# A change to a kernel

A Trainium2 kernel in raw Bass. Each change is traced through the code before it is run; then its result is given, and at the end why.

## The inputs

From the reference program:

~~~python
kernel_name = 'mk_xattn_ffn_d2_seqx_r4_88db03'
~~~

The reference program's inputs, by name, type and shape:

~~~text
x: float32 [8, 512, 256]
ctx_1024: float32 [8, 512, 256]
mask_BxS2_bf1: bool [8, 512]
L0_xattn_Wq: float32 [256, 256]
L0_xattn_bq: float32 [256]
L0_xattn_Wk: float32 [256, 256]
L0_xattn_bk: float32 [256]
L0_xattn_Wv: float32 [256, 256]
L0_xattn_bv: float32 [256]
L0_xattn_Wo: float32 [256, 256]
L0_xattn_bo: float32 [256]
L0_ffn_gate_w: float32 [16, 256]
L0_ffn_e_bias: float32 [16]
L0_ffn_gate_proj: float32 [16, 128, 256]
L0_ffn_up_proj: float32 [16, 128, 256]
L0_ffn_down_proj: float32 [16, 256, 128]
L0_ffn_shared_gate_w: float32 [128, 256]
L0_ffn_shared_up_w: float32 [128, 256]
L0_ffn_shared_down_w: float32 [256, 128]
L1_xattn_gm: float32 [256]
L1_xattn_bm: float32 [256]
L1_xattn_gl: float32 [256]
L1_xattn_bl: float32 [256]
L1_xattn_Wq: float32 [256, 1024]
L1_xattn_Wk: float32 [256, 1024]
L1_xattn_Wv: float32 [256, 1024]
L1_xattn_Wo: float32 [1024, 256]
L1_ffn_gate_w: float32 [8, 256]
L1_ffn_w_gate: float32 [8, 256, 352]
L1_ffn_w_up: float32 [8, 256, 352]
L1_ffn_w_down: float32 [8, 352, 256]
L1_ffn_sw_gate: float32 [256, 704]
L1_ffn_sw_up: float32 [256, 704]
L1_ffn_sw_down: float32 [704, 256]
~~~

## The kernel

This version passes the check below. Parts that the changes do not touch are left out, as marked.

~~~python
from contextlib import ExitStack
import concourse.bass as bass
from concourse import mybir
P = 128
B, S, D = 8, 512, 256
TPB = S // P
NT = B * TPB
DC = D // P
EPS = 1e-5
H0 = 16
HD0 = D // H0
STRIDE = 16
KPH = S // STRIDE
SCALE0 = HD0 ** -0.5
E0, G0, I0 = 16, 4, 128
PG0 = E0 // G0
TOPG0, TOPK0 = 2, 4
N0 = E0 + 1
H1, HD1 = 16, 64
INNER = H1 * HD1
KEYS = 2 * S
NKT = KEYS // P
SCALE1 = HD1 ** -0.5
NPAIR = H1 // 2
NQUAD = H1 // 4
MASKED = 1.0e30
# ... lines 27 to 30 left out
ROUTE_SCALE = 2.5
# ... lines 32 to 34 left out
ALU = mybir.AluOpType
ACT = mybir.ActivationFunctionType
AX = mybir.AxisListType
HI, LO = 0, 1
PASSES = [(LO, HI), (HI, LO), (HI, HI)]
class Counted:
    def __init__(self, sem, base=0):
        self.sem, self.base, self.n = sem, base, 0
    def done(self, instruction, by=1):
        instruction.then_inc(self.sem, by)
        self.n += by
        return self.base + self.n
    def now(self):
        return self.base + self.n
def scope(nc, ctx):
    def sb(name, shape, dt=F32):
        return ctx.enter_context(nc.sbuf_tensor(name, shape, dt))
    def ps(name, shape, dt=F32):
        return ctx.enter_context(nc.psum_tensor(name, shape, dt))
    def sem(name):
        return ctx.enter_context(nc.semaphore(name))
    return sb, ps, sem
def ln_sems(sem, tag):
    return {n: sem(f"{tag}_{n}") for n in ("stats", "cleared", "moments", "var", "sd", "rstd", "xhat")}
LN_STATS, LN_ONE = TPB, 1
# ... lines 60 to 75 left out
def ln_scalar(act, s, n, ve):
    act.wait_ge(s["var"], n + 1)
    act.activation(ve[:, :], ve[:, :], ACT.Sqrt).then_inc(s["sd"], 1)
def layer0_attention(nc, io, res, ident):
    with ExitStack() as ctx:
        sb, ps, sem = scope(nc, ctx)
        xT = sb("a_xT", [P, DC, B * S])
        cT = sb("a_cT", [P, DC, B * S])
        with ExitStack() as inner:
# ... lines 85 to 98 left out
            with nc.Block() as block:
                @block.sync
                def _(sp):
                    with sp.Fori(0, B // 2) as i:
                        for k in range(2):
                            b = 2 * i + k
                            sp.wait_ge(x_out, b + 1)
                            sp.dma_start(res[:, bass.ds(b * TPB, TPB), :],
                                         io["x"][bass.ds(b, 1)].rearrange("b (t p) d -> p (b t) d", p=P)
                                         ).then_inc(x_in[k], 16)
                @block.gpsimd
                def _(pool):
                    with pool.Fori(0, B // 2) as i:
                        for k in range(2):
                            b = 2 * i + k
                            pool.wait_ge(c_out, b + 1)
                            for t in range(TPB):
                                hpt = P // KPH
                                pool.dma_start(cin[:, k, t, :],
                                               io["ctx"][bass.ds(b, 1)].rearrange(
                                                   "b (j h) d -> (b h) j d", h=STRIDE)[t * hpt:(t + 1) * hpt]
                                               ).then_inc(c_in[k], 16)
                @block.vector
                def _(dve):
                    for k in range(2):
                        dve.memset(ahead[:, k:k + 1], 0.0).then_inc(x_out, 1)
                    with dve.Fori(0, B // 2) as i:
                        for k in range(2):
                            b = 2 * i + k
                            dve.wait_ge(x_in[k], 16 * i + 16)
                            ln_vector(dve, ls, b, lambda t: res[:, bass.ds(b * TPB + t, 1), :].rearrange(
                                "p a d -> p (a d)"), st, mv, ve, rs, lambda t: xh[:, k, t, :])
                            dve.wait_ge(x_turned, b + 1)
                            dve.tensor_copy(xT[:, :, bass.ds(b * S, S)], px[k][:, :, :]).then_inc(x_out, 1)
                @block.scalar
                def _(act):
                    for k in range(2):
                        act.copy(ahead[:, 2 + k:3 + k], ident[:, 0:1]).then_inc(c_out, 1)
                    with act.Fori(0, B // 2) as i:
                        for k in range(2):
                            b = 2 * i + k
                            ln_scalar(act, ls, b, ve)
                            act.wait_ge(c_turned, b + 1)
                            act.copy(cT[:, :, bass.ds(b * S, S)], pc[k][:, :, :]).then_inc(c_out, 1)
                @block.tensor
                def _(pe):
# ... lines 145 to 161 left out
        with ExitStack() as inner:
# ... lines 163 to 167 left out
            KT = sb2("a_KT", [P, DC, S // 2])
            VT = sb2("a_VT", [P, DC, S // 2])
            QT = sb2("a_QT", [P, DC, S])
# ... lines 171 to 173 left out
            PT = sb2("a_PT", [P, 4, S])
            OT = sb2("a_OT", [P, DC, S])
# ... lines 176 to 190 left out
            with nc.Block() as block:
                @block.sync
                def _(sp):
                    for n in "qkvo":
                        sp.dma_start(w[n][:, :, :], io[f"w{n}0"]).then_inc(w_in, 16)
                    for n in "qkv":
                        sp.dma_start(bias[n][:, :], io[f"b{n}0"]).then_inc(w_in, 16)
                    sp.dma_start(bo[:, :], io["bo0"].partition_broadcast(P)).then_inc(w_in, 16)
                @block.gpsimd
                def _(pool):
                    for k, (free, n) in enumerate(((v_ready, 2), (o_ready, 2), (y_added, 2), (p_ready, 1),
                                                   (shifted, 1), (s_done, 1), (vk_turned, 1), (pv_done, 1))):
                        pool.memset(ahead[:, k:k + 1], 0.0).then_inc(free, n)
                    pool.memset(own[:, :], 1.0).then_inc(own_ready, 1)
                    pool.wait_ge(own_ready, 1)
                    v = own[:, :].rearrange("p (h j) -> p h j", j=KPH)
                    pool.affine_select(out=v, in_=v, compare_op=ALU.is_ge, fill=0.0, base=0,
                                       pattern=[[-HD0, H0 // 2], [0, KPH]], channel_multiplier=1).then_inc(own_ready, 1)
                    pool.wait_ge(own_ready, 2)
                    pool.affine_select(out=v, in_=v, compare_op=ALU.is_ge, fill=0.0, base=HD0 - 1,
                                       pattern=[[HD0, H0 // 2], [0, KPH]], channel_multiplier=-1).then_inc(own_ready, 1)
                @block.tensor
                def _(pe):
                    pe.wait_ge(w_in, 128)
                    with pe.Fori(0, B) as b:
                        pe.wait_ge(v_ready, b * 2 + 2)
# ... lines 217 to 236 left out
                        def scores(qt):
                            if qt == 0:
                                pe.wait_ge(k_ready, b * 2 + 2)
                                pe.wait_ge(q_ready, b * 2 + 2)
                                pe.wait_ge(y_added, b * 2 + 2)
                            else:
                                pe.wait_ge(shifted, b * TPB + qt)
                            for c in range(DC):
                                last = pe.matmul(pS[:, qt % 2, c * 256:(c + 1) * 256],
                                                 QT[:, c, qt * P:(qt + 1) * P], KT[:, c, :], start=True, stop=True)
                            last.then_inc(s_done, 1)
# ... lines 248 to 277 left out
                def _(dve):
                    dve.wait_ge(w_in, 128)
                    dve.wait_ge(own_ready, 3)
                    with dve.Fori(0, B) as b:
# ... lines 282 to 298 left out
                            def heads(a):
                                return a.rearrange("p (h j) -> p h j", j=KPH)
                            def each(a):
                                return a.rearrange("p (h o) -> p h o", o=1).to_broadcast([P, H0, KPH])
# ... lines 303 to 333 left out
                def _(act):
                    with act.Fori(0, B) as b:
                        act.wait_ge(vk_turned, b + 2)
                        act.wait_ge(pv_done, 2 * b + 1)
                        act.copy(Vk[:, :, :].rearrange("p a d -> p (a d)"), pT[:, 0, :]).then_inc(vk_ready, 1)
                        for qt in range(TPB):
                            n = b * TPB + qt + 1
# ... lines 341 to 346 left out
def moe_routes(nc, io, res, ident, XH, Wt, tag, E, route):
    with ExitStack() as ctx:
        sb, ps, sem = scope(nc, ctx)
# ... lines 350 to 352 left out
        st = sb(f"{tag}_st", [P, TPB, 6])
# ... lines 354 to 363 left out
        with nc.Block() as block:
            @block.sync
            def _(sp):
                sp.dma_start(gate[:, :, :], io[f"{tag}_gate"]).then_inc(gate_in, 16)
                r["sync"](sp)
            @block.vector
            def _(dve):
                with dve.Fori(0, B // 2) as i:
                    for k in range(2):
                        b = 2 * i + k
                        ln_vector(dve, ls, b, lambda t: res[:, bass.ds(b * TPB + t, 1), :].rearrange(
                            "p a d -> p (a d)"), st, mv, ve, rs, lambda t: xh[:, k, t, :])
                        dve.wait_ge(x_copied, b + 3)
                        dve.tensor_copy(XH[:, HI, :, bass.ds(b * S, S)], xs[:, k, :, :]).then_inc(hi_done, 1)
                r["vector"](dve)
            @block.gpsimd
            def _(pool):
                for k in range(2):
                    pool.memset(ahead[:, k:k + 1], 0.0).then_inc(lo_done, 1)
                with pool.Fori(0, B // 2) as i:
                    for k in range(2):
                        b = 2 * i + k
                        pool.wait_ge(hi_done, b + 1)
                        for c in range(DC):
                            ins = pool.tensor_tensor(XH[:, LO, c, bass.ds(b * S, S)], xs[:, k, c, :],
                                                     XH[:, HI, c, bass.ds(b * S, S)].bitcast(F32), ALU.subtract)
                        ins.then_inc(lo_done, 1)
                r["gpsimd"](pool)
            @block.scalar
            def _(act):
                for k in range(2):
                    act.copy(ahead[:, 2 + k:3 + k], ident[:, 0:1]).then_inc(x_copied, 1)
                with act.Fori(0, B // 2) as i:
                    for k in range(2):
                        b = 2 * i + k
                        ln_scalar(act, ls, b, ve)
                        act.wait_ge(turned, b + 1)
                        act.wait_ge(lo_done, b + 1)
                        act.wait_ge(logits_done, b + 1)
                        act.copy(xs[:, k, :, :], px[k][:, :, :]).then_inc(x_copied, 1)
                r["scalar"](act)
            @block.tensor
# ... lines 406 to 427 left out
def over(a, n, axis):
    if axis == "last":
        return a.rearrange("p (m o) -> p m o", o=1).to_broadcast([P, a.shape[1], n])
    return a.rearrange("p (o m) -> p o m", o=1).to_broadcast([P, n, a.shape[1]])
# ... lines 432 to 466 left out
def make_before(pool, before, E, s):
    pool.memset(before[:, :, :], 1.0).then_inc(s, 1)
    pool.wait_ge(s, 1)
    pool.affine_select(out=before[:, :, :], in_=before[:, :, :], compare_op=ALU.is_ge, fill=0.0, base=-1,
                       pattern=[[1, E], [-1, E]], channel_multiplier=0).then_inc(s, 1)
# ... lines 472 to 478 left out
    before = sb(f"{tag}_before", [P, E0, E0])
    bias_in, before_done, scored, steps = (sem(f"{tag}_{n}") for n in ("bias_in", "before_done", "scored", "steps"))
    def sync(sp):
        sp.dma_start(ebias[:, :], io["ebias"].partition_broadcast(P)).then_inc(bias_in, 16)
    def gpsimd(pool):
        make_before(pool, before, E0, before_done)
    def scalar(act):
        act.wait_ge(logits_done, B + 2)
        act.activation(sg[:, :], pl[:, :, :].rearrange("p t e -> p (t e)"), ACT.Sigmoid).then_inc(scored, 1)
# ... lines 488 to 509 left out
def moe_experts(nc, io, res, ident, XH, Wt, tag, NX, F):
    fch = [(f, min(P, F - f)) for f in range(0, F, P)]
    NF = len(fch)
    UPE = B * NF
    GU = 2 * DC * F
    whole = F // P
    nsplit = 2 if F % P else 1
    AHEAD = 2
    with ExitStack() as ctx:
        sb, ps, sem = scope(nc, ctx)
# ... lines 520 to 533 left out
        NW = 1 + nsplit
        LOADS = 2 + (nsplit - 1)
        def gu_view(w, g, k):
            return w[(g * DC + k) * F:(g * DC + k + 1) * F]
        def pieces(e2):
            k = e2 % 2
            yield Wgu[k][:, :, :], raw_gu[:, :], P
            if whole:
                yield (Wd[k][:, :, 0:whole, :].rearrange("p a f d -> p a (f d)"),
                       raw_d[:, 0:whole, :].rearrange("p f d -> p (f d)"), P)
            if F % P:
                yield Wd[k][0:F % P, :, whole, :], raw_d[0:F % P, whole, :], F % P
        def segments():
            tail = NX % 2 or 2
            return (NX - tail) // 2, tail
        loops, tail = segments()
        def for_units(eng, emit):
            with eng.Fori(0, loops) as i:
                for j in range(2):
                    for u in range(UPE):
                        emit(2 * i + j, j, u, False)
            for j in range(tail):
                for u in range(UPE):
                    emit(NX - tail + j, j, u, j == tail - 1 and u == UPE - 1)
        with nc.Block() as block:
            @block.sync
            def _(sp):
                def load(e, first=False):
                    if not first:
                        sp.wait_ge(w_lo, NW * e)
                    sp.dma_start(raw_gu[:, :], io[f"{tag}_gu"][bass.ds(e, 1)].rearrange("a p n -> (a p) n")
                                 ).then_inc(raw_in, 16)
                    if whole:
                        sp.dma_start(raw_d[:, 0:whole, :], io[f"{tag}_d"][bass.ds(e, 1), 0:whole * P].rearrange(
                            "a (f p) d -> p (a f) d", p=P)).then_inc(raw_in, 16)
                    if F % P:
                        sp.dma_start(raw_d[0:F % P, whole:whole + 1, :], io[f"{tag}_d"][
                            bass.ds(e, 1), whole * P:F].rearrange("a p d -> p a d")).then_inc(raw_in, 16)
                load(0, True)
                with sp.Fori(1, NX) as e:
                    load(e)
            def next_pair(e, j, u):
                return (e + 1, (j + 1) % 2, 0) if u == UPE - 1 else (e, j, u + 1)
            @block.tensor
            def _(pe):
                def gate_up(e, j, u):
                    n, f = divmod(u, NF)
                    f0, fw = fch[f]
                    U = e * UPE + u
# ... lines 583 to 594 left out
                def down(e, j, u):
                    n, f = divmod(u, NF)
                    f0, fw = fch[f]
                    U = e * UPE + u
# ... lines 599 to 613 left out
                def emit(e, j, u, last):
                    if not last:
                        gate_up(*next_pair(e, j, u))
                    down(e, j, u)
                for_units(pe, emit)
            @block.scalar
            def _(act):
                def split(e, j):
                    act.wait_ge(raw_in, 16 * LOADS * (e + 1))
                    act.wait_ge(d_done, e * UPE - UPE + AHEAD if not isinstance(e, int) or e > 1 else AHEAD)
                    for out, raw, rows in pieces(j):
                        act.copy(out[:, HI, :], raw).then_inc(w_hi, 1)
                split(0, 0)
                def emit(e, j, u, last):
                    n, f = divmod(u, NF)
                    fw = fch[f][1]
                    U = e * UPE + u
                    act.wait_ge(gu_done, U + 1)
                    act.wait_ge(mult_done, U + 1)
                    act.activation(sl[0:fw, u % 2, :], pG[u % 2][0:fw, :], ACT.Silu).then_inc(silu_done, 1)
                    act.wait_ge(mult_done, U + 1 + AHEAD)
                    act.wait_ge(d_done, U + 1)
                    act.copy(hs[0:fw, u % 2, HI, :], hf[0:fw, u % 2, :]).then_inc(hi_done, 1)
                    if u == 1 and not (isinstance(e, int) and e == NX - 1):
                        split(e + 1, (j + 1) % 2)
                for_units(act, emit)
            @block.gpsimd
            def _(pool):
                for k in range(AHEAD):
                    pool.memset(ahead[:, k:k + 1], 0.0).then_inc(lo_done, 1)
                def split(e, j):
                    for m, (out, raw, rows) in enumerate(pieces(j)):
                        pool.wait_ge(w_hi, NW * e + m + 1)
                        pool.tensor_tensor(out[:, LO, :], raw, out[:, HI, :].bitcast(F32), ALU.subtract
                                           ).then_inc(w_lo, 1)
                split(0, 0)
                def emit(e, j, u, last):
                    n, f = divmod(u, NF)
                    fw = fch[f][1]
                    U = e * UPE + u
                    pool.wait_ge(hi_done, U + 1)
                    pool.tensor_tensor(hs[0:fw, u % 2, LO, :], hf[0:fw, u % 2, :],
                                       hs[0:fw, u % 2, HI, :].bitcast(F32), ALU.subtract).then_inc(lo_done, 1)
                    if u == 1 and not (isinstance(e, int) and e == NX - 1):
                        split(e + 1, (j + 1) % 2)
                for_units(pool, emit)
            @block.vector
            def _(dve):
# ... lines 662 to 665 left out
                def mult(e, j, u):
                    n, f = divmod(u, NF)
                    fw = fch[f][1]
                    U = e * UPE + u
                    dve.wait_ge(silu_done, U + 1)
                    dve.wait_ge(lo_done, U + 1)
                    dve.tensor_tensor(hf[0:fw, u % 2, :], sl[0:fw, u % 2, :], pU[u % 2][0:fw, :], ALU.mult
                                      ).then_inc(mult_done, 1)
                def add(e, n):
                    dve.wait_ge(d_done, e * UPE + NF * (n + 1) + AHEAD)
                    dve.wait_ge(added, TPB * (e * B + n) + 2 * TPB)
                    for t in range(TPB):
                        tile = n * TPB + t
                        dve.scalar_tensor_tensor(res[:, tile, :], pY[n % 2][:, t, :], Wt[:, tile, bass.ds(e, 1)],
                                                 res[:, tile, :], ALU.mult, ALU.add).then_inc(added, 1)
                mult(0, 0, 0)
                def emit(e, j, u, last):
                    if not last:
                        mult(*next_pair(e, j, u))
                    if u % NF == NF - 1:
                        add(e, u // NF)
                for_units(dve, emit)
def layer0_ffn(nc, io, res, ident):
    with ExitStack() as ctx:
        sb, ps, sem = scope(nc, ctx)
        Wt = sb("m0_Wt", [P, NT, N0])
        XH = sb("m0_XH", [P, 2, DC, B * S], F32R)
        moe_routes(nc, io, res, ident, XH, Wt, "m0", E0, route0)
        moe_experts(nc, io, res, ident, XH, Wt, "e0", N0, I0)
# ... lines 695 to 698 left out
    before = sb(f"{tag}_before", [P, E1, E1])
    before_done, shifted, exp_done, steps = (sem(f"{tag}_{n}") for n in ("before_done", "shifted", "exp_done", "steps"))
    def sync(sp):
        pass
    def gpsimd(pool):
        make_before(pool, before, E1, before_done)
    def scalar(act):
        act.wait_ge(shifted, 1)
        act.activation(lg[:, :], lg[:, :], ACT.Exp).then_inc(exp_done, 1)
# ... lines 708 to 725 left out
def layer1_ffn(nc, io, res, ident):
    with ExitStack() as ctx:
        sb, ps, sem = scope(nc, ctx)
        Wt = sb("m1_Wt", [P, NT, N1])
        XH = sb("m1_XH", [P, 2, DC, B * S], F32R)
        moe_routes(nc, io, res, ident, XH, Wt, "m1", E1, route1)
        moe_experts(nc, io, res, ident, XH, Wt, "e1", N1, F1)
def layer1_keys_in(nc, io, res, ident, kv, wsp, mb):
    with ExitStack() as ctx:
        sb, ps, sem = scope(nc, ctx)
# ... lines 736 to 757 left out
        with nc.Block() as block:
# ... lines 759 to 779 left out
            def _(pool):
# ... lines 781 to 786 left out
                pool.wait_ge(m_ready, 2)
                pool.dma_start(mb, mrow[:, :].bitcast(F32)).then_inc(m_out, 16)
                pool.wait_ge(w_in, 48)
                for q in range(NQUAD):
                    pool.wait_ge(wq_hi, q + 1)
# ... lines 792 to 801 left out
            def _(act):
                for m, n in enumerate("kvq"):
                    act.dma_start(wr[:, m, :, :], io[f"w{n}1"]).then_inc(w_in, 16)
                with act.Fori(0, B) as b:
                    ln_scalar(act, lsc, b, vev[0])
                    ln_scalar(act, lsl, 2 * b, vev[1])
                    ln_scalar(act, lsl, 2 * b + 1, vev[1])
                    for m in range(2):
                        act.wait_ge(y_done, DC * (2 * b + m + 1) + 2 * DC)
                        act.wait_ge(kv_out[m], 16 * b + 16)
                        act.copy(ys[:, m, HI, :, :], yf[:, m, :, :]).then_inc(y_hi, 1)
                act.wait_ge(w_in, 48)
                for q in range(NQUAD):
                    if q:
# ... lines 816 to 845 left out
            def _(pe):
                with pe.Fori(0, B // 2) as i:
                    for k in range(2):
                        b = 2 * i + k
                        for m, done in enumerate((TPB * (b + 1), TPB * (2 * b + 2))):
                            pe.wait_ge((lsc, lsl)[m]["xhat"], done)
                            pe.wait_ge(y_done, DC * (2 * b + m + 1))
                            for t in range(TPB):
                                for c in range(DC):
                                    last = pe.transpose(px[m][:, c, t * P:(t + 1) * P],
                                                        xh[m][:, k, t, c * P:(c + 1) * P], ident[:, :])
                            last.then_inc(turned, 1)
WHOLE = (
# ... lines 859 to 862 left out
SHARED = ("K0", "K1", "Q", "V0", "V1", "V2", "V3", "den", "Y0", "Y1")
class Step:
    def __init__(self, g, parity, half, b=None, batch_half=None, off=None):
        self.g, self.parity, self.by2, self.b, self.batch_half, self.off = g, parity, half, b, batch_half, off
NSTEP = B * NPAIR
def misc_uses(g0, parity):
    last = isinstance(g0, int) and g0 >= NSTEP - 1
    return [u for u in WHOLE[parity] if u in SHARED and not (g0 == 0 and u[0] in "dY")
            and not (last and u[0] in "KQV")]
PROLOGUE = ["K0", "K1", "Q", "V0", "V1", "V2", "V3"]
def use_before(st):
    if isinstance(st.g, int):
        if st.g == -1:
            return 0
        if st.g == 0:
            return len(PROLOGUE)
        if st.g == NSTEP:
            return 8 * (NSTEP - 1) + 2 + 3
    return 8 * st.g + (2 if st.parity else 4)
def uses_of(st):
    if isinstance(st.g, int):
        if st.g == -1:
            return PROLOGUE
        if st.g in (0, NSTEP - 1, NSTEP):
            return misc_uses(st.g, st.parity)
    return misc_uses(None, st.parity)
def use(st, name):
    return use_before(st) + uses_of(st).index(name) + 1
def order(st):
    if isinstance(st.g, int) and st.g == -1:
        return [(u, 0) for u in PROLOGUE] + [("S", c) for c in range(4 * TPB)] + [("N", 0)]
    uses = uses_of(st)
    epilogue = isinstance(st.g, int) and st.g == NSTEP
    out = []
    for u in WHOLE[st.parity]:
# ... lines 898 to 912 left out
def for_steps(eng, emit, unroll_halves=False):
    emit(Step(-1, 1, None))
    emit(Step(0, 0, 0, 0, 0, 0))
    def four(b, h):
        for off in range(1, 5):
            emit(Step(8 * b + 4 * h + off, off % 2, 4 * b + 2 * h + off // 2, b, h, off))
    with eng.Fori(0, B - 1) as b:
        if unroll_halves:
            four(b, 0)
            four(b, 1)
        else:
            with eng.Fori(0, 2) as h:
                four(b, h)
    four(B - 1, 0)
    for off in range(1, 4):
        emit(Step(NSTEP - 4 + off, off % 2, NSTEP // 2 - 2 + off // 2, B - 1, 1, off))
    emit(Step(NSTEP, 0, NSTEP // 2, B - 1, 1, 4))
def layer1_pairs(nc, io, res, ident, kv_d, wsp, mb):
    with ExitStack() as ctx:
        sb, ps, sem = scope(nc, ctx)
        kv = sb("d_kv", [P, 2, DC, KEYS], F32R)
        W = [sb(f"d_W{k}", [P, 2, 3, DC, 256], F32R) for k in range(2)]
        K1, K2 = ([[sb(f"d_{n}{j}{h}", [P, KEYS], F32R) for h in range(2)] for j in range(2)] for n in ("K1", "K2"))
        Q0, Q1, Q2 = ([[sb(f"d_{n}{j}{h}", [P, S], F32R) for h in range(2)] for j in range(2)]
                      for n in ("Q0", "Q1", "Q2"))
        V = [sb(f"d_V{k}", [P, NKT, 256]) for k in range(2)]
        pr = sb("d_pr", [P, 4, 2, S])
        acc = sb("d_acc", [P, 2, 2, S])
        osb = sb("d_osb", [P, 2, S])
        rb = sb("d_rb", [P, S])
        OT = sb("d_OT", [P, 2, S])
        Wo = sb("d_Wo", [P, NPAIR, D])
        nm2 = sb("d_nm2", [P, 2, 8, 2])
        nm = sb("d_nm", [P, 2, 8])
        ones = sb("d_ones", [P, HD1])
        onerow = sb("d_onerow", [1, KEYS], F32R)
        ahead = sb("d_ahead", [P, 8])
        pT = [ps(f"d_pT{k}", [P, 2, S]) for k in range(2)]
        pS = ps("d_pS", [P, 2, S])
        pO = ps("d_pO", [P, S])
        pm = ps("d_pm", [P, S])
        (set_up, set_rows, wo_in, kv_in, misc_done, misc_read, k_hi, q_hi, s_done, max_done, m_done, m_copied,
         st_done, exp_done, pv_done, acc_done, o_copied, ot_done, r_done) = (sem("d_" + n) for n in (
             "set_up set_rows wo_in kv_in misc_done misc_read k_hi q_hi s_done max_done m_done m_copied st_done "
             "exp_done pv_done acc_done o_copied ot_done r_done").split())
        w_in = [sem(f"d_w_in{k}") for k in range(2)]
        copies = [sem(f"d_copies{k}") for k in range(2)]
        own = (slice(0, HD1), slice(HD1, P))
        other = (slice(HD1, P), slice(0, HD1))
        row0 = (HD1, 0)
        NCOPY = 16 * 8
        PT = 4
        tiles = {h: h for h in range(2)}
        def pair(st):
            if isinstance(st.g, int) and st.g == -1:
                return 0, 0, 0
            return (st.parity + 1) % 2, st.g + 1, st.by2 + (1 if st.parity else 0)
        with nc.Block() as block:
            @block.sync
            def _(sp):
                sp.dma_start(kv[:, :, :, :].bitcast(F32), kv_d[0]).then_inc(kv_in, 16)
                for k in range(2):
                    sp.dma_start(W[k][:, :, :, :, :].bitcast(F32), wsp[k]).then_inc(w_in[k], 16)
                sp.dma_start(Wo[:, :, :], io["wo1"]).then_inc(wo_in, 16)
                sp.wait_ge(set_up, 14)
                for j in range(2):
                    for h in range(2):
                        sp.dma_start(K2[j][h][row0[h]:row0[h] + 1, :].bitcast(F32), onerow[:, :].bitcast(F32)).then_inc(set_rows, 16)
                        for q in (Q0, Q2):
                            sp.dma_start(q[j][h][row0[h] + 1:row0[h] + 2, :].bitcast(F32), onerow[:, 0:S].bitcast(F32)).then_inc(set_rows, 16)
                sp.wait_ge(set_rows, 12 * 16)
                def emit(st):
                    j, gp, by2 = pair(st)
                    first = isinstance(st.g, int) and st.g == -1
                    for what, _ in order(st):
                        if what == "K1":
                            if first or st.off == 0:
                                bb = 0
                            elif st.batch_half == 1 and st.off == 3:
                                bb = st.b + 1
                            elif st.batch_half == 1 and st.off == 4:
                                bb = st.b + 1
                            else:
                                bb = st.b
                            sp.wait_ge(k_hi, 4 * gp + 4)
                            for h in range(2):
                                sp.dma_start(K2[j][h][own[h], :].bitcast(F32), K1[j][h][own[h], :].bitcast(F32)).then_inc(copies[j], 16)
                                sp.dma_start(K2[j][h][row0[h] + 1:row0[h] + 2, :].bitcast(F32),
                                             mb[bass.ds(bb, 1), :]).then_inc(copies[j], 16)
                        if what == "Q":
                            sp.wait_ge(q_hi, 2 * gp + 2)
                            for h in range(2):
                                for q, rows in ((Q1, other), (Q0, own)):
                                    sp.dma_start(q[j][h][rows[h], :].bitcast(F32), Q1[j][h][own[h], :].bitcast(F32)).then_inc(copies[j], 16)
                            if not first and not st.parity and st.off:
                                k = 1 if st.off == 2 else 0
                                nq = (2 * st.batch_half + (3 if st.off == 2 else 4)) % NQUAD
                                sp.wait_ge(misc_done, use(st, "Q"))
                                if not (isinstance(st.g, int) and st.g >= NSTEP - 4 + 2):
                                    sp.dma_start(W[k][:, :, :, :, :].bitcast(F32), wsp[nq]).then_inc(w_in[k], 16)
                                if st.batch_half == 1 and st.off == 2 and not isinstance(st.b, int):
                                    sp.dma_start(kv[:, :, :, :].bitcast(F32), kv_d[bass.ds(st.b + 1, 1)].rearrange(
                                        "b p a c n -> (b p) a c n")).then_inc(kv_in, 16)
                            if not first and st.off == 0:
                                sp.wait_ge(misc_done, use(st, "Q"))
                                sp.dma_start(W[0][:, :, :, :, :].bitcast(F32), wsp[2]).then_inc(w_in[0], 16)
                for_steps(sp, emit, unroll_halves=True)
            @block.tensor
            def _(pe):
                pe.wait_ge(set_rows, 12 * 16)
                pe.wait_ge(set_up, 14)
                pe.wait_ge(wo_in, 16)
                def emit(st):
                    first = isinstance(st.g, int) and st.g == -1
                    j, gp, by2 = pair(st)
                    nq = 0 if first else (gp_quad := None)
                    names = uses_of(st)
                    T = None if first else NKT * st.g
                    q = st.parity
                    def bank(name):
                        n = use(st, name)
                        if not (isinstance(n, int) and n == 1):
                            pe.wait_ge(misc_read, n - 1)
                    if first or st.off == 0:
                        wk = 0
                    else:
                        wk = {1: 1, 2: 1, 3: 0, 4: 0}[st.off]
                    def project(w, i):
                        for c in range(DC):
                            for n, (wp, xp) in enumerate(PASSES):
                                last = pe.matmul(pm[:, :], W[wk][:, wp, w, c, j * P:(j + 1) * P],
                                                 kv[:, xp, c, i * S:(i + 1) * S], start=(c == 0 and n == 0),
                                                 stop=(c == DC - 1 and n == len(PASSES) - 1))
                        last.then_inc(misc_done, 1)
                    def outputs(par, s, tt, vb):
                        pe.wait_ge(exp_done, tt + 1 + 2)
                        for h in range(2):
                            last = pe.matmul(pO[own[h], :], V[vb][:, s, par * P + h * HD1:par * P + (h + 1) * HD1],
                                             pr[:, s % PT, h, :], start=(s == 0), stop=(s == NKT - 1),
                                             skip_group_check=True)
                        last.then_inc(pv_done, 1)
                    if not first:
                        vb_now = {0: 0, 1: 0, 2: 1, 3: 1, 4: 0}[st.off]
                    for what, n in order(st):
                        if what in ("K0", "K1"):
                            bank(what)
                            if what == "K0":
                                if first:
                                    pe.wait_ge(kv_in, 16)
                                    pe.wait_ge(w_in[0], 16)
                                elif st.off in (1, 3):
                                    pe.wait_ge(w_in[wk], 16 * (st.by2 // 2 + 1) if isinstance(st.by2, int) else
                                               16 * (2 * st.b + st.batch_half) + (16 if st.off == 1 else 32))
                                    if st.off == 3:
                                        pe.wait_ge(kv_in, 16 * (st.b + st.batch_half + 1))
                            project(0, n if False else int(what[1]))
                        elif what == "Q":
                            bank(what)
                            project(2, 1)
                        elif what[0] == "V":
                            i = int(what[1])
                            bank(what)
                            for t in range(2):
                                kt = 2 * i + t
                                for c in range(DC):
                                    for m, (xp, wp) in enumerate(PASSES):
                                        last = pe.matmul(pm[:, t * 256:(t + 1) * 256],
                                                         kv[:, xp, c, kt * P:(kt + 1) * P], W[wk][:, wp, 1, c, :],
                                                         start=(c == 0 and m == 0),
                                                         stop=(c == DC - 1 and m == len(PASSES) - 1))
                            last.then_inc(misc_done, 1)
                        elif what == "S":
                            m, (h, qt) = n % 2, divmod(n // 2, TPB)
                            if n == 0:
                                pe.wait_ge(copies[j], NCOPY * (by2 + 1))
                                if not first:
                                    pe.wait_ge(m_copied, 2 * gp)
                            if n > 1:
                                pe.wait_ge(max_done, 17 * gp + n - 1)
                            pe.matmul(pS[:, m, :], Q0[j][h][:, qt * P:(qt + 1) * P],
                                      K2[j][h][:, m * S:(m + 1) * S], start=True, stop=True).then_inc(s_done, 1)
                        elif what == "M":
                            pe.wait_ge(max_done, 17 * st.g + 17)
                            for h in range(2):
                                for qt in range(TPB):
                                    last = pe.matmul(pS[row0[h]:row0[h] + 1, 0, qt * P:(qt + 1) * P],
                                                     nm[:, q, h * TPB + qt:h * TPB + qt + 1], ident[:, :],
                                                     start=True, stop=True)
                            last.then_inc(m_done, 1)
                        elif what == "ST":
                            s = n
                            if s == 0:
                                pe.wait_ge(m_copied, 2 * st.g + 2)
                                prev = Step(-1, 1, None) if isinstance(st.g, int) and st.g == 0 else (
                                    Step(0, 0, 0) if isinstance(st.g, int) and st.g == 1 else
                                    Step(st.g - 1, 1 - st.parity, None))
                                pe.wait_ge(misc_read, use(prev, "Q"))
                            pe.wait_ge(exp_done, T + s + 1)
                            for h in range(2):
                                pe.matmul(pT[s % 2][:, h, :], K1[q][h][:, s * P:(s + 1) * P], Q1[q][h][:, :],
                                          start=True, stop=False)
                                last = pe.matmul(pT[s % 2][:, h, :], K2[q][h][:, s * P:(s + 1) * P], Q2[q][h][:, :],
                                                 start=False, stop=True)
                            last.then_inc(st_done, 1)
# ... lines 1117 to 1120 left out
                        elif what == "den":
                            bank(what)
                            pe.wait_ge(acc_done, 7 * st.g + 7)
                            for h in range(2):
                                last = pe.matmul(pm[own[h], :], ones[:, :], acc[:, 1 - q, h, :],
                                                 start=True, stop=True, skip_group_check=True)
                            last.then_inc(misc_done, 1)
                        elif what[0] == "Y":
                            i = int(what[1])
                            bank(what)
                            pe.wait_ge(ot_done, st.g + 2)
                            wo = Wo[:, bass.ds(4 * st.batch_half + st.off - 1, 1), :].rearrange("p a d -> p (a d)")
                            for t in range(2):
                                tt = 2 * i + t
# ... lines 1135 to 1137 left out
                for_steps(pe, emit)
            @block.scalar
            def _(act):
                for k in range(2):
                    act.copy(ahead[:, k:k + 1], ident[:, 0:1]).then_inc(exp_done, 1)
                act.copy(ahead[:, 2:3], ident[:, 0:1]).then_inc(o_copied, 1)
                def emit(st):
                    first = isinstance(st.g, int) and st.g == -1
                    j, gp, by2 = pair(st)
                    q = st.parity
                    for what, n in order(st):
                        if what in ("K0", "K1"):
                            i = int(what[1])
                            act.wait_ge(misc_done, use(st, what))
                            if not (isinstance(st.g, int) and st.g <= 0):
                                act.wait_ge(st_done, NKT * st.g)
                            for h in range(2):
                                act.copy(K1[j][h][own[h], i * S:(i + 1) * S], pm[own[h], :]).then_inc(k_hi, 1)
                        elif what == "Q":
                            act.wait_ge(misc_done, use(st, what))
                            for h in range(2):
                                act.mul(Q1[j][h][own[h], :], pm[own[h], :], SCALE1).then_inc(q_hi, 1)
                        elif what[0] == "V":
                            i = int(what[1])
                            vb = 0 if first else {1: 1, 3: 0}[st.off]
                            act.wait_ge(misc_done, use(st, what))
                            if not first:
                                act.wait_ge(pv_done, NKT * st.g + PT)
                            act.copy(V[vb][:, 2 * i:2 * i + 2, :].rearrange("p a n -> p (a n)"), pm[:, :]
                                     ).then_inc(misc_read, 1)
                        elif what == "M":
                            act.wait_ge(m_done, st.g + 1)
                            act.copy(Q2[q][0][row0[0]:row0[0] + 1, :], pS[row0[0]:row0[0] + 1, 0, :]
                                     ).then_inc(m_copied, 1)
                        elif what == "den":
                            act.wait_ge(misc_done, use(st, what))
                            act.wait_ge(ot_done, st.g + 1)
                            act.copy(rb[:, :], pm[:, :]).then_inc(misc_read, 1)
                        elif what == "ST":
                            T = NKT * st.g + n
                            act.wait_ge(st_done, T + 1)
                            act.wait_ge(pv_done, T + 1)
                            act.wait_ge(acc_done, 7 * st.g + 7 + (n - 3 if n < 4 else max(n - 4, 1)))
                            act.activation(pr[:, n % PT, :, :], pT[n % 2][:, :, :], ACT.Exp).then_inc(exp_done, 1)
                        elif what == "O":
                            act.wait_ge(pv_done, NKT * st.g + NKT + PT)
                            act.wait_ge(ot_done, st.g + 1)
                            act.copy(osb[:, q, :], pO[:, :]).then_inc(o_copied, 1)
                for_steps(act, emit)
            @block.vector
            def _(dve):
                for k in range(2):
                    dve.memset(ahead[:, 3 + k:4 + k], 0.0).then_inc(ot_done, 1)
                def emit(st):
                    j, gp, by2 = pair(st)
                    q = st.parity
                    for what, n in order(st):
                        if what in ("K0", "K1"):
                            i = int(what[1])
                            for h in range(2):
                                dve.wait_ge(k_hi, 4 * gp + 2 * i + h + 1)
                                ins = dve.tensor_tensor(K1[j][h][other[h], i * S:(i + 1) * S], pm[own[h], :],
                                                        K1[j][h][own[h], i * S:(i + 1) * S].bitcast(F32),
                                                        ALU.subtract)
                            ins.then_inc(misc_read, 1)
                        elif what == "Q":
                            for h in range(2):
                                dve.wait_ge(q_hi, 2 * gp + h + 1)
                                ins = dve.scalar_tensor_tensor(Q2[j][h][own[h], :], pm[own[h], :], SCALE1,
                                                               Q1[j][h][own[h], :].bitcast(F32), ALU.mult,
                                                               ALU.subtract)
                            ins.then_inc(misc_read, 1)
                        elif what == "S":
                            dve.wait_ge(s_done, 16 * gp + n + 1)
                            dve.tensor_reduce(nm2[:, j, n // 2, n % 2:n % 2 + 1], pS[:, n % 2, :], AX.X,
                                              ALU.max, negate=True).then_inc(max_done, 1)
                        elif what == "N":
                            dve.wait_ge(max_done, 17 * gp + 16)
                            dve.tensor_tensor(nm[:, j, :], nm2[:, j, :, 0], nm2[:, j, :, 1], ALU.min
                                              ).then_inc(max_done, 1)
# ... lines 1218 to 1239 left out
            def _(pool):
# ... lines 1241 to 1248 left out
                def emit(st):
# ... lines 1250 to 1252 left out
                    for s in range(1, NKT):
                        T = NKT * st.g + s
# ... lines 1255 to 1265 left out
def layer1_attention(nc, io, res, ident):
    kv = nc.dram_tensor("kv_split", (B, P, 2, DC, KEYS), F32, kind="Internal").ap()
    wsp = nc.dram_tensor("w_split", (NQUAD, P, 2, 3, DC, 256), F32, kind="Internal").ap()
    mb = nc.dram_tensor("mask_bias", (B, KEYS), F32, kind="Internal").ap()
    layer1_keys_in(nc, io, res, ident, kv, wsp, mb)
    layer1_pairs(nc, io, res, ident, kv, wsp, mb)
PHASES = [layer0_attention, layer0_ffn, layer1_attention, layer1_ffn]
def network(nc, io, out):
    with ExitStack() as ctx:
        sb, ps, sem = scope(nc, ctx)
# ... lines 1276 to 1281 left out
            def _(pool):
                pool.memset(ident[:, :], 0.0).then_inc(id_ready, 1)
                pool.wait_ge(id_ready, 1)
                pool.affine_select(out=ident[:, :], in_=ident[:, :], compare_op=ALU.not_equal, fill=1.0, base=0,
                                   pattern=[[-1, P]], channel_multiplier=1).then_inc(id_ready, 1)
# ... lines 1287 to 1290 left out
            def _(sp):
                sp.dma_start(out.rearrange("b (t p) d -> p (b t) d", p=P), res[:, :, :]).then_inc(stored, 16)
                sp.wait_ge(stored, 16)
def _rows(a):
    return a.reshape(-1, P, a.shape[-1]).transpose(1, 0, 2)
def _gate_up(np, parts):
    out = []
    for ws in parts:
        w = np.concatenate(ws).transpose(0, 2, 1)
        out.append(w.reshape(w.shape[0], DC, P, -1).transpose(0, 2, 1, 3).reshape(w.shape[0], P, -1))
    return np.concatenate(out, axis=2)
def _widths(w):
    return w.reshape(D, NS1, F1).transpose(1, 2, 0)
# ... lines 1304 to 1326 left out
def kernel(**inputs):
# ... lines 1328 to 1333 left out
    for name, a in laid_out(_np, {k: _np.asarray(v) for k, v in inputs.items()}).items():
        arrays[f"in_{name}_dram"] = a
        io[name] = nc.dram_tensor(f"in_{name}_dram", a.shape, _mybir.dt.from_np(a.dtype), kind="ExternalInput").ap()
    out = nc.dram_tensor("out_0_dram", (B, S, D), F32, kind="ExternalOutput").ap()
# ... lines 1338 to 1341 left out
~~~

## The check

Each version is built for the chip and then run in the instruction-level simulator with its race detector on. The run must end, and the outputs must be finite and agree with the reference within bounds. A version can fail by a data race, a semaphore race, a deadlock, NaN or inf, wrong values, a read of memory that it has not written, or a refusal by the build. The simulator fills memory that was never written with NaN and refuses most reads of bytes that still belong to an earlier tile.

## Change 1, to the kernel above

~~~diff
--- before.py
+++ after.py
@@ -956,11 +956,12 @@
              "set_up set_rows wo_in kv_in misc_done misc_read k_hi q_hi s_done max_done m_done m_copied st_done "
              "exp_done pv_done acc_done o_copied ot_done r_done").split())
         w_in = [sem(f"d_w_in{k}") for k in range(2)]
-        copies = [sem(f"d_copies{k}") for k in range(2)]
+        mask_in = [sem(f"d_mask_in{k}") for k in range(2)]
+        copied = sem("d_copied")
         own = (slice(0, HD1), slice(HD1, P))
         other = (slice(HD1, P), slice(0, HD1))
         row0 = (HD1, 0)
-        NCOPY = 16 * 8
+        NCOPY = 6
         PT = 4
         tiles = {h: h for h in range(2)}
         def pair(st):
@@ -996,14 +997,9 @@
                                 bb = st.b
                             sp.wait_ge(k_hi, 4 * gp + 4)
                             for h in range(2):
-                                sp.dma_start(K2[j][h][own[h], :].bitcast(F32), K1[j][h][own[h], :].bitcast(F32)).then_inc(copies[j], 16)
                                 sp.dma_start(K2[j][h][row0[h] + 1:row0[h] + 2, :].bitcast(F32),
-                                             mb[bass.ds(bb, 1), :]).then_inc(copies[j], 16)
+                                             mb[bass.ds(bb, 1), :]).then_inc(mask_in[j], 16)
                         if what == "Q":
-                            sp.wait_ge(q_hi, 2 * gp + 2)
-                            for h in range(2):
-                                for q, rows in ((Q1, other), (Q0, own)):
-                                    sp.dma_start(q[j][h][rows[h], :].bitcast(F32), Q1[j][h][own[h], :].bitcast(F32)).then_inc(copies[j], 16)
                             if not first and not st.parity and st.off:
                                 k = 1 if st.off == 2 else 0
                                 nq = (2 * st.batch_half + (3 if st.off == 2 else 4)) % NQUAD
@@ -1084,7 +1080,8 @@
                         elif what == "S":
                             m, (h, qt) = n % 2, divmod(n // 2, TPB)
                             if n == 0:
-                                pe.wait_ge(copies[j], NCOPY * (by2 + 1))
+                                pe.wait_ge(copied, NCOPY * gp + NCOPY)
+                                pe.wait_ge(mask_in[j], 32 * by2 + 32)
                                 if not first:
                                     pe.wait_ge(m_copied, 2 * gp)
                             if n > 1:
@@ -1153,10 +1150,18 @@
                                 act.wait_ge(st_done, NKT * st.g)
                             for h in range(2):
                                 act.copy(K1[j][h][own[h], i * S:(i + 1) * S], pm[own[h], :]).then_inc(k_hi, 1)
+                            if i:
+                                for h in range(2):
+                                    act.wait_ge(k_hi, 4 * gp + 3 + h)
+                                    act.copy(K2[j][h][own[h], :], K1[j][h][own[h], :].bitcast(F32)).then_inc(copied, 1)
                         elif what == "Q":
                             act.wait_ge(misc_done, use(st, what))
                             for h in range(2):
                                 act.mul(Q1[j][h][own[h], :], pm[own[h], :], SCALE1).then_inc(q_hi, 1)
+                            for q_, rows in ((Q0, own), (Q1, other)):
+                                for h in range(2):
+                                    act.wait_ge(q_hi, 2 * gp + h + 1)
+                                    act.copy(q_[j][h][rows[h], :], Q1[j][h][own[h], :].bitcast(F32)).then_inc(copied, 1)
                         elif what[0] == "V":
                             i = int(what[1])
                             vb = 0 if first else {1: 1, 3: 0}[st.off]
~~~

### Trace

1. The diff, hunk by hunk.
- Hunk 1: `copies[0..1]` gives way to `mask_in[0..1]` and one `copied`; `NCOPY` goes from 128 to 6.
- Hunk 2: the sync queue loses the DMAs K1→K2, Q1→Q1 (other half), Q1→Q0 and the wait `sp.wait_ge(q_hi, 2 * gp + 2)`; the two mask-row DMAs increment `mask_in[j]`.
- Hunk 3: TensorE's first "S" waits on `copied >= 6*gp + 6` and `mask_in[j] >= 32*by2 + 32`.
- Hunk 4: ScalarE makes six copies per pair: `K2[j][h][own[h]]` after "K1"; `Q0[j][h][own[h]]` and `Q1[j][h][other[h]]` after "Q".

2. Indices. `pair` gives (j, gp, by2): g=-1 → (0,0,0); g=0 → (1,1,0); g=1 → (0,2,1); g=2 → (1,3,1); g=62 → (1,63,31). `misc_uses` drops K, Q and V for g ≥ 63, so gp=63 is the last pair. The lines of `WHOLE` and `order` that fix positions within a step are left out.

3. Is `copied` counted right? Each pair adds 2 + 4 = 6. TensorE waits for 6, 12, 18 and finally 384. All increments come from ScalarE, whose queue is strict FIFO according to the Trainium skill, "PSUM — Partial Sum Buffer". The value 6·gp+6 therefore names one instruction, the last Q1 copy of pair gp. One counter for both buffers is unambiguous.

4. Is `mask_in[j]` unambiguous? Two DMAs add 32 per use of buffer j. For j=0 the waits are 32 (gp=0) and 64 (gp=2); for j=1 they are 32 (gp=1), 64 (gp=3) and 1024 (gp=63). Every waited value is a full total of the DMAs issued so far. Could pair gp+2's DMAs fill pair gp's count? They are issued after `sp.wait_ge(k_hi, 4 * gp + 4)` for gp+2, in step g=gp+1. There ScalarE's K copies follow `misc_done`, raised by TensorE projections that stand after pair gp's "S" wait of step gp−1 in TensorE's program. For gp=0 that is 32 awaited in the prologue, against the next j=0 DMAs after `k_hi >= 12`. The later DMAs cannot start before the earlier wait has passed.

5. ScalarE reading its own writes. "K0" takes `k_hi` to 4gp+1 and 4gp+2, "K1" to 4gp+3 (h=0) and 4gp+4 (h=1). `act.wait_ge(k_hi, 4 * gp + 3 + h)` gives 3 and 4 at gp=0, 255 and 256 at gp=63. That covers both column halves of `K1[j][h][own[h], :]`. `act.wait_ge(q_hi, 2 * gp + h + 1)` gives 1 and 2 at gp=0, matching the two `act.mul`. Each wait is met by an earlier instruction of the same engine, so none can block for ever.

6. Overlap with VectorE during the same pair. VectorE writes `K1[j][h][other[h]]` and `Q2[j][h][own[h]]`, and reads the `own` halves of K1 and Q1. ScalarE's new copies read those same `own` halves and write K2, Q0 and `Q1[j][h][other[h]]`. The shared bytes are only read, and they are in SBUF. No new copy touches `pm`.

7. Overwriting K2 while TensorE reads it. `K2[j]` was last read by "S" of pair gp−2 and by "ST" of step gp−2 = g−1, where `q` equals j. `act.wait_ge(st_done, NKT * st.g)` precedes the K copies: 8 at g=1 and 496 at g=62, which is every "ST" of steps 0 to g−1. Matmuls complete in program order, so the earlier "S" reads are done as well. At g=−1 and g=0 the buffers 0 and 1 have no earlier reader. The set-up writes (partly left out, at lines 1241 to 1248) and the `onerow` DMAs come first: TensorE waits on `set_rows` and `set_up` before any projection, and ScalarE waits on `misc_done` from that projection.

8. Overwriting Q0 and Q1. `Q0[j]` is read by "S" of pair gp−2, in step g−2, and `Q1[j]` by "ST" of step g−1. The "Q" branch of ScalarE waits on `misc_done >= use(st, "Q")`, raised by the projection of step g. That matmul follows all "ST" and "S" of earlier steps in TensorE's order, which protects both tensors wherever "Q" stands in the step.

9. Readers of the new bytes. "S" reads Q0 and K2 behind the two new waits. "ST" of step gp reads `Q1[q]` whole and `K2[q]`, and has no wait on `copied` of its own. It comes after the "S" of pair gp, issued in step gp−1 on the same engine behind `copied >= 6gp+6`. The old `copies` wait stood at the same place. VectorE's writes are still covered by `pe.wait_ge(misc_read, use(prev, "Q"))`.

10. The removed sync wait. `q_hi` guarded only the deleted DMAs. The W and `kv` reloads keep `sp.wait_ge(misc_done, use(st, "Q"))`, unchanged. Are two W loads on one `w_in[k]` now in flight together? The step-0 reload of W[0] follows `misc_done` of projections that waited on `w_in[0] >= 16`; later reloads follow projections gated by `pe.wait_ge(w_in[wk], ...)`. The mask DMA writes one row of `K2[j][h]`, row 65 for h=0 and row 1 for h=1, outside `own[h]`, so it is disjoint from ScalarE's K2 write. Its own guard against earlier readers, `k_hi`, still implies the `st_done` wait.

11. Deadlock. The new copies wait only on ScalarE's own counters and follow, in the same branch, the instructions whose increments released the old DMAs. TensorE's "S" already depended on those branches through `k_hi`, `q_hi` and the sync queue. No wait edge on another engine is added.

12. Operand legality. The K2 and Q0 copies keep their partitions, 0–63 or 64–127, with 1024 or 512 four-byte elements. The Q1 copy shifts partitions: 0–63 → 64–127 for h=0, and the reverse for h=1. Source and destination are disjoint halves, each starting at 0 or 64 through dim 0. The Trainium skill, "SBUF — State Buffer", states that each operand has its own start address and that the instruction has one channel count, here 64 on both sides. The start-partition refusal on the skill's page "VectorE: DVE Perf Modes" concerns the SBUF inputs of VectorE instructions. On a shifted ScalarE output the Trainium skill does not say, so this stays open as a risk; the encoding can express it. The outputs are written as F32R by ScalarE, the type TensorE reads.

13. Values. The source is `Q1[...]` or `K1[...]` in its `own` half, already written as F32R, and read through `.bitcast(F32)`. Writing it again as F32R reproduces the same value, so K2, Q0 and Q1 hold what the DMAs delivered. Space does not grow, and one semaphore is added.

14. Weighing. The counts match, every waited value is unambiguous, and reads and overwrites are ordered. The riskiest new access is ScalarE's overwrite of `K2[j][h][own[h], :]` against the previous step's "ST", closed by `act.wait_ge(st_done, NKT * st.g)`. The remaining risk is a build refusal of the partition-shifted Q1 copy. The version is forecast to pass.

Verdict before the run: it passes the check (chance of passing: 82 in 100).

### Result

The version failed with a data race.

~~~text
RaceCondition: Single-core race (core 0)
READ(d_W0) without proper synchronization with prior op WRITE(d_W0) that updates d_w_in0 to 256, but this READ only waited on d_w_in0 >= 240. The prior op is SDMA packets on HWDGE queue of SP (qSPDynamicHW) engines 0,1,2,3,4,5,6,7,8,9,10,11,12,13,14,15 (#270 on engine 0).
Prior Instruction I-3828 :  SP DMACopy wait:S[d_misc_done]>=R[SP_tmp_3825] out=[dt.float32@d_W0_set:[[3072, 128], [1, 3072]]] in=[dt.float32@w_split_set+786432:[[3072, 128], [1, 3072]]] queue=qSPDynamicHW mode=Copy oob_is_err=True cce_op=AluOpType.bypass single_packet=False ant_dge_precooked=True  update:S[d_w_in0]+=16
Current Instruction I-5491 :  PE Matmult wait:S[d_kv_in]>=128 out=[dt.float32@d_pm_set:[[512, 128], [1, 512]]] in=[dt.float32r@d_kv_set:[[4096, 128], [1, 512]], dt.float32r@d_W0_set+1536:[[3072, 128], [1, 128]]] start_tensor_calc=True stop_tensor_calc=False tile_size=(128, 128) tile_position=(0, 0) 
~~~

## Trying a fix

TensorE reads `W[0]` after waiting only for `d_w_in0 >= 240`, while SP's load brings it to 256. `kv_in >= 128` places the read at b=7, half 0, off 3, g=59. Loads of `W[0]` total 32 after step 0 and 256 after g=56. There `by2` is the integer 29, so `st.by2 // 2 + 1` gives 240, whereas the register form gives 256. The removed copies hid this: their strongly ordered increments followed the W write on its engines, and "S" awaited them in `copies`. Deleting those `sp.dma_start` lines exposed it. The repair is the right count at off 3, keeping 240 and 256 at off 1. The `W[0]` load at g=60 has no reader and no printed wait; it can be skipped.

~~~diff
--- before.py
+++ after.py
@@ -1005,5 +1005,5 @@
                                 nq = (2 * st.batch_half + (3 if st.off == 2 else 4)) % NQUAD
                                 sp.wait_ge(misc_done, use(st, "Q"))
-                                if not (isinstance(st.g, int) and st.g >= NSTEP - 4 + 2):
+                                if not (isinstance(st.g, int) and st.g >= NSTEP - 4):
                                     sp.dma_start(W[k][:, :, :, :, :].bitcast(F32), wsp[nq]).then_inc(w_in[k], 16)
                                 if st.batch_half == 1 and st.off == 2 and not isinstance(st.b, int):
@@ -1058,5 +1058,5 @@
                                     pe.wait_ge(w_in[0], 16)
                                 elif st.off in (1, 3):
-                                    pe.wait_ge(w_in[wk], 16 * (st.by2 // 2 + 1) if isinstance(st.by2, int) else
+                                    pe.wait_ge(w_in[wk], 16 * ((st.by2 + 1) // 2 + 1) if isinstance(st.by2, int) else
                                                16 * (2 * st.b + st.batch_half) + (16 if st.off == 1 else 32))
                                     if st.off == 3:
~~~

At g=59 the wait becomes 16 * (30 // 2 + 1) = 256, the load named in the message. For by2=28 and 30 it stays 240 and 256 on `w_in[1]`, which both totals reach. With the g=60 load skipped, `w_in[0]` ends at 256 and nothing waits for 272, so no deadlock arises. The load at g=58 still serves g=61. The remaining risk is another ordering that the deleted DMAs supplied in the last steps or the next phase. Chance of passing: 88 in 100.

The patched version passed the check.

The run bears out the 256 wait: the check passes; the patched version was not run on a chip. The patch cures the fault and keeps the six ScalarE copies. It gives up no needed load, since no printed projection uses `W[0]` after step 60's reload. Both hunks ran together, and no message showed a fault in the g=60 load.

## Why change 1 failed

The short wait stands in the passing kernel as well. The Trainium skill, "DMA: Bandwidth & Descriptors", states that a DMA's semaphore write lands only after every earlier write of the same DMA engine, and that the engine count is the largest number up to 16 that divides the slowest dimension above size 1 on both sides. By that rule the deleted 64-partition copies used 16 engines. The split of the one-row mask DMAs that remain is not printed; the report implies that their increments did not cover the whole W[0] write. By that page only the full count means landed, and 240 is the total without this load, so a chip could read stale weights where nothing else covers the load. The load is issued in step 56 and read in step 59 (not run on a chip).

The trace in hindsight. Step 10 went wrong: "later reloads follow projections gated by `pe.wait_ge(w_in[wk], ...)`". It accepted that wait without evaluating it, and asked only whether two loads were in flight, never whether the reader waits for the latest load. Evaluating both printed branches at b=7, half 0, off=3 shows that they disagree, and this was visible before the run.

Step 10 listed only the sync queue's removed wait, and step 9 treated the new waits as equivalent because "The old `copies` wait stood at the same place". Neither asked which earlier DMAs the old wait on `copies[j]` also covered. Step 14's "reads and overwrites are ordered" was therefore false for W[0].

The counts in steps 3, 4 and 5 recount correctly. The open risk of step 12, the partition-shifted Q1 copy, was no fault in this check: the patched version keeps it and the build accepted it (chip not run).

To carry over. When DMAs are removed or replaced by engine copies, list the earlier DMAs whose completion the removed semaphore wait also implied, and evaluate each one's own wait numerically, in both the loop branch and the unrolled integer branch.
